# A change to a kernel

A Trainium2 kernel in raw Bass. Each change is traced through the code before it is run; then its result is given, and at the end why.

## The inputs

From the reference program:

~~~python
kernel_name = 'mk_adaln_d2_jaxref_r8_9ef1ff'
~~~

The reference program's inputs, by name, type and shape:

~~~text
L0_attn_x: float32 [2, 1024, 128]
L0_attn_Wq: float32 [128, 128]
L0_attn_bq: float32 [128]
L0_attn_Wl: float32 [128, 32]
L0_attn_bl: float32 [32]
L0_attn_Wk: float32 [32, 128]
L0_attn_bk: float32 [128]
L0_attn_Wv: float32 [32, 128]
L0_attn_bv: float32 [128]
L0_attn_Wo: float32 [128, 128]
L0_attn_bo: float32 [128]
L0_ffn_router_w: float32 [8, 128]
L0_ffn_w1_w: float32 [8, 512, 128]
L0_ffn_w1_b: float32 [8, 512]
L0_ffn_w2_w: float32 [8, 128, 512]
L0_ffn_w2_b: float32 [8, 128]
L0_ffn_wg_w: float32 [8, 512, 128]
L0_ffn_wg_b: float32 [8, 512]
L0_c: float32 [2, 128]
L0_wmod: float32 [128, 768]
L1_attn_Wq: float32 [128, 128]
L1_attn_bq: float32 [128]
L1_attn_Wk: float32 [128, 128]
L1_attn_bk: float32 [128]
L1_attn_Wv: float32 [128, 128]
L1_attn_bv: float32 [128]
L1_attn_Wo: float32 [128, 128]
L1_attn_bo: float32 [128]
L1_ffn_shared_w1: float32 [512, 128]
L1_ffn_shared_w2: float32 [128, 512]
L1_ffn_experts_w1: float32 [8, 512, 128]
L1_ffn_experts_w2: float32 [8, 128, 512]
L1_ffn_gate_w: float32 [8, 128]
L1_c: float32 [2, 128]
L1_wmod: float32 [128, 768]
~~~

## The kernel

This version passes the check below. Parts that the changes do not touch are left out, as marked.

~~~python
from contextlib import ExitStack
import numpy as np
import concourse.bass as bass
from concourse import mybir
F32 = mybir.dt.float32
BF16 = mybir.dt.bfloat16
I32 = mybir.dt.int32
ALU = mybir.AluOpType
ACT = mybir.ActivationFunctionType
AX = mybir.AxisListType
P = 128
B, S = 2, 1024
T = B * S
NT = T // P
BT = S // P
HEADS, DH = 16, 8
HG = 4
GB = HEADS // HG
NG = B * GB
LAT = 32
E, FF = 8, 512
FC = FF // P
HALF = 512
NH = T // HALF
PIECES = 3
KR = PIECES * PIECES * DH
KM = KR + PIECES
KD = PIECES * DH
KX = (2 * PIECES - 1) * DH
SCALE = float(DH) ** -0.5
EPS_LN = 1e-5
EPS_NORM = 1e-6
BIG = 1e30
TOP = 2
MT = (TOP * T + E * (P - 1)) // P
RING = 3
AHEAD = 6
ROUND = 12
SAFE_SCORE = 60.0
C_ID, C_BLOCK, C_SEL, C_IOTA = 0, 128, 256, 384
C_HEAD = C_IOTA + NT * E
C_TRI = C_HEAD + HEADS
C_ONES = C_TRI + P
C_ROW = C_ONES + P
C_STEP = C_ROW + P
C_BEFORE = C_STEP + NT
C_PAIR = C_BEFORE + E * E
C_SPARE = C_PAIR + 2 * NT
C_PART = C_SPARE + MT
C_END = C_PART + 1
(V_BQ0, V_BK0, V_BL0, V_BQ1, V_CT) = (0, 1, 2, 3, 4)
V_EPS = V_CT + 2 * B
V_END = V_EPS + 1
R_BV0, R_BKV1, R_BO1 = 0, 128, 384
R_END = 512
(A_WQ0, A_WL0, A_RT0, A_WQ1, A_WKV1, A_WO1, A_RT1) = (0, 128, 160, 168, 296, 552, 680)
A_END = 688
W1_W = 2 * FF
def build(nc, x_in, consts_in, vecs_in, rows_in, attnw_in, lowrank_in, wo0_in, wmod_in, w2b_in, hb_in, up0_in,
          down0_in, shared1_in, exp1_in, out):
    q_scr = nc.dram_tensor("q_pieces", [NG, KD + PIECES, HG * S], BF16, kind="Internal").ap()
    k_scr = nc.dram_tensor("k_pieces", [NG, KX + PIECES, HG * S], BF16, kind="Internal").ap()
    hb_scr = nc.dram_tensor("hidden_bias_pieces", [PIECES, E * 2 * FF], BF16, kind="Internal").ap()
    h_scr = nc.dram_tensor("mixture_in", [T, P], F32, kind="Internal").ap()
    y_scr = [nc.dram_tensor(f"mixture_out{l}", [TOP * T + MT * P, P], F32, kind="Internal").ap() for l in range(2)]
    with ExitStack() as ctx:
        def sb(name, shape, dt=F32):
            return ctx.enter_context(nc.sbuf_tensor(name, shape, dt))
        def ps(name, shape):
            return ctx.enter_context(nc.psum_tensor(name, shape, F32))
        def sem(name):
            return ctx.enter_context(nc.semaphore(name))
        SAB = [ps("bank01", [P, 2 * HALF]), ps("bank23", [P, 2 * HALF])]
        B4, B5, B6, B7 = (ps(f"bank{i}", [P, HALF]) for i in (4, 5, 6, 7))
        consts = sb("consts", [P, C_END])
        ident = consts[:, C_ID:C_ID + P]
        block_mask = consts[:, C_BLOCK:C_BLOCK + P]
        den_sel = consts[:, C_SEL:C_SEL + P]
        iota = consts[:, C_IOTA:C_HEAD].rearrange("p (t e) -> p t e", e=E)
        vecs = sb("vecs", [P, V_END])
        rows = sb("rows", [P, R_END])
        attnw = sb("attnw", [P, A_END])
        lowrank = sb("lowrank", [LAT, 2 * P])
        wo0 = sb("wo0", [P, GB, P])
        wo0g = sb("wo0g", [P, B, GB, P])
        wo1g = sb("wo1g", [P, B, P])
        bo1g = sb("bo1g", [P, B, P])
        w2b = sb("w2b", [E, P])
        ones3 = sb("ones3", [PIECES, P], BF16)[:, :]
# ... lines 90 to 96 left out
        X = sb("X", [P, NT, P])
        hT = sb("hT", [P, T])
        XN = sb("XN", [P, B, BT, P])
        GT = sb("GT", [P, E, NT])
# ... lines 101 to 131 left out
        ACC = R1[:, E * W1_W:E * W1_W + T].rearrange("p (i d) -> p i d", d=P)
# ... lines 133 to 139 left out
        PR = R2[:, :].rearrange("p (n h t) -> p n h t", n=4, h=HG)
        BR = R2[0:PIECES, 0:E * FF].bitcast(BF16).rearrange("p (e w) -> p e w", e=E)
        H = R2[:, 0:2 * FC * HALF].rearrange("p (n f t) -> p n f t", n=2, f=FC)
# ... lines 143 to 147 left out
        KVW = 2 * P + 4
        attn1 = []
        for R in (R3, R2):
            ZQ, TQ, QF = (R[:, i * S:(i + 1) * S] for i in range(3))
            TK, KF = (R[:, i * S:(i + 1) * S].rearrange("p (i d) -> p i d", i=BT) for i in (3, 4))
            KVt = R[:, 5 * S:5 * S + BT * KVW].rearrange("p (i d) -> p i d", i=BT)
            KVB = R[:, 5 * S + BT * KVW:5 * S + BT * KVW + P + HEADS]
            NRM = R[:, 3 * S:3 * S + BT * HEADS].rearrange("p (i h) -> p i h", h=HEADS)
# ... lines 156 to 161 left out
        PV_sb = R4[:, 0:2 * HALF].rearrange("p (n t) -> p n t", n=2)
        den_r = R4[:, 2 * HALF:3 * HALF]
# ... lines 164 to 169 left out
        SQ = R2[:, 6144:8192].rearrange("p (n t) -> p n t", n=2)
# ... lines 171 to 189 left out
        s_kqx = [sem("first_max_rows_even_loaded"), sem("first_max_rows_odd_loaded")]
# ... lines 191 to 193 left out
        s_st, s_ex, s_pv, s_pve, s_den, s_denr, s_at = (sem(n) for n in (
            "scores_ready", "probs_ready", "pv_done", "pv_evacuated", "den_spread", "den_recip", "attn_normed"))
# ... lines 196 to 203 left out
        def both(name):
            return [sem(f"{name}{l}") for l in range(2)]
# ... lines 206 to 216 left out
        SMALL = 4
        WTS = 2
        GI = GB
        ATT_UNITS = 2 * BT
        block = ctx.enter_context(nc.Block())
        @block.sync
        def _(sp):
            def load_x(b):
                sp.dma_start(X[:, b * BT:(b + 1) * BT, :], x_in[b].rearrange("(i p) d -> p i d", p=P)).then_inc(s_x[b], 16)
# ... lines 226 to 240 left out
            def load_products(g, k, signal):
                for turn in range(PIECES):
                    at = slice(turn * KD, (turn + 1) * KD)
                    sp.dma_start(Kb[at, k, :], k_scr[g, turn * DH:turn * DH + KD, :].rearrange("g r t -> (g r) t"))\
                      .then_inc(signal, 16)
                    sp.dma_start(Qb[at, k, :], q_scr[g, 0:KD, :].rearrange("g r t -> (g r) t")).then_inc(signal, 16)
            def load_max_rows(g, k, signal):
                sp.dma_start(Kb[KR:KM, k, :], k_scr[g, KX:KX + PIECES, :].rearrange("g r t -> (g r) t")).then_inc(signal, 16)
                sp.dma_start(Qb[KR:KM, k, :], q_scr[g, KD:KD + PIECES, :].rearrange("g r t -> (g r) t")).then_inc(signal, 16)
# ... lines 250 to 263 left out
            for k in range(2):
                sp.wait_ge(s_kqm[k], 32 * PIECES)
                sp.wait_ge(s_kqx[k], 32)
            sp.wait_ge(s_flag, 1)
            flag = sp.value_load(need_max[0:1, 0:1], min_val=0, max_val=1)
# ... lines 269 to 282 left out
            with sp.Fori(1, NG // 2) as i:
                for k in range(2):
                    sp.wait_ge(s_st, (i * 2 + (k - 1)) * (2 * ATT_UNITS))
                    load_products(bass.ds(i * 2 + k, 1), k, s_kq[k])
                    load_max_rows(bass.ds(i * 2 + k, 1), k, s_kq[k])
            sp.wait_ge(s_st, NG * 2 * ATT_UNITS)
            for e in range(0, E, 2):
                sp.dma_start(W0up[:, e:e + 2, :], up0_in[:, e:e + 2, :]).then_inc(s_w0u, 16)
            sp.wait_ge(s_pv, NG * ATT_UNITS + 4)
            sp.dma_start(W0dn, down0_in).then_inc(s_w0d, 16)
            sp.wait_ge(s_hbs, 16)
# ... lines 294 to 316 left out
        def add_mixture(eng, link, layer, b):
            eng.wait_ge((s_acc0, s_ac)[layer], (B, NH)[layer])
            eng.wait_ge(s_yt[b], 16 * TOP * (layer + 1))
            a, x = ACC[:, b * BT:(b + 1) * BT, :], X[:, b * BT:(b + 1) * BT, :]
            for c in range(TOP):
                y = Yt[:, c, b * BT:(b + 1) * BT, :]
                link(eng.tensor_tensor(y, y, gsel[:, c, b * BT:(b + 1) * BT].unsqueeze(2).to_broadcast([P, BT, P]), ALU.mult))
                link(eng.tensor_tensor(a, a, y, ALU.add))
            link(eng.tensor_tensor(a, a, gmod[:, layer, 1, b, :].unsqueeze(1).to_broadcast([P, BT, P]), ALU.mult))
            eng.tensor_tensor(x, x, a, ALU.add).then_inc(s_res[b], 1)
        @block.gpsimd
        def _(pool):
            count = [0]
            def link(ins):
                count[0] += 1
                ins.then_inc(s_pool, 1)
                pool.wait_ge(s_pool, count[0])
# ... lines 334 to 349 left out
            with pool.Fori(1, NG // 2) as i:
                for k in range(2):
                    pool.wait_ge(s_pv, (i * 2 + (k - 1)) * ATT_UNITS + 4)
                    pool.tensor_copy(Vg[:, k, :, :, 0:DH],
                                     V_all[:, bass.ds(i * 2 + k, 1), :, :, :].rearrange("p g i h d -> p (g i) h d")).then_inc(s_vg, 1)
            for layer in range(2):
                def gather(j):
                    pool.indirect_dma_start(Xg[:, j % AHEAD, :], None, h_scr,
                                            bass.IndirectOffsetOnAxis(tok_i[:, j:j + 1], 0)).then_inc(s_xg[layer][j % AHEAD], 16)
# ... lines 359 to 376 left out
        def _(act):
            act.wait_ge(s_vecs, 16)
            act.activation(silu_c[:, :], vecs[:, V_CT:V_EPS], ACT.Silu).then_inc(s_silu, 1)
            def spread(v):
                act.wait_ge(s_var, v + 1)
                act.activation(sd[:, :], mv[:, :, 1], ACT.Sqrt, bias=vecs[:, V_EPS:V_END]).then_inc(s_sd, 1)
            def modulate(v):
                step, b = divmod(v, B)
                layer, c = divmod(step, 2)
                act.wait_ge(s_tr, v + 1)
                for half in range(2):
                    last = act.activation(hT[:, b * S + half * HALF:b * S + (half + 1) * HALF], (B6, B7)[half][:, :],
                                          ACT.Identity, scale=modc[:, layer, 3 * c + 1, b:b + 1],
                                          bias=modc[:, layer, 3 * c, b:b + 1])
                last.then_inc(s_ht, 1)
            def latent(b):
                for half in range(2):
                    act.wait_ge(s_lat, 2 * b + half + 1)
                    act.activation(lat[b][:, half * HALF:(half + 1) * HALF], (B4, B5)[half][0:LAT, :], ACT.Identity,
                                   bias=vecs[0:LAT, V_BL0:V_BL0 + 1]).then_inc(s_latsb, 1)
            def first_piece(b, n):
                act.wait_ge((s_qmm, s_kmm)[n], b + 1)
                bias = vecs[:, V_BQ0 + n:V_BQ0 + n + 1]
                act.activation(pieces[:, b, n, 0, :], SAB[n][:, :], ACT.Identity, bias=bias)
                if b:
                    act.wait_ge(s_nb, 2 * n + 2)
                act.activation(SQ[:, n, :], SAB[n][:, :], ACT.Square, bias=bias).then_inc(s_sq, 1)
            spread(0)
            modulate(0)
            latent(0)
            spread(1)
            first_piece(0, 0)
            modulate(1)
            first_piece(0, 1)
            latent(1)
            first_piece(1, 0)
            first_piece(1, 1)
            act.wait_ge(s_rowmm, 1)
            act.activation(gmod[:, :, 0:2].rearrange("p l k b d -> p l (k b d)"),
                           SAB[0][:, :].rearrange("p (l w) -> p l w", l=2), ACT.Copy).then_inc(s_row, 1)
            act.wait_ge(s_flag, 1)
            flag = act.value_load(need_max[0:1, 0:1], min_val=0, max_val=1)
            with act.If(flag != 0):
                for k in range(2):
                    act.sem_inc(s_scr2[k], 16)
                with act.Fori(0, NG // 2) as i:
                    for k in range(2):
                        act.wait_ge(s_m3, i * 2 + k + 1)
                        act.dma_start(q_scr[bass.ds(i * 2 + k, 1), KD:KD + PIECES, :].rearrange("g r (x t) -> (g x) r t", t=P),
                                      m3[:, k, :, :]).then_inc(s_scr2[k], 16)
            act.sem_inc(s_ex, 2)
            with act.Fori(0, NG // GI) as i:
                for v in range(GI * ATT_UNITS):
                    n = i * (GI * ATT_UNITS) + v
                    for pair in range(2):
                        act.wait_ge(s_st, n * 2 + (pair + 1))
                        act.wait_ge(s_pv, n + 1)
                        act.activation(PR[:, v % 4, 2 * pair:2 * pair + 2, :], SAB[pair][:, :].rearrange("p (h t) -> p h t", h=2),
                                       ACT.Exp, scale=SCALE).then_inc(s_ex, 1)
            def gate_exp(layer):
                act.wait_ge(s_gx, layer + 1)
                if layer == 0:
                    act.activation(gate_w[:, 1], gate_w[:, 0], ACT.Exp).then_inc(s_ge, 1)
                else:
                    act.activation(gate_s[:, 5], gate_s[:, 4], ACT.Exp).then_inc(s_ge, 1)
            def expert_tiles(layer):
                def unit(j, k):
                    act.wait_ge(s_g[layer], j + 1)
                    if layer == 0:
                        act.activation(act_out[:, k % 2, :], (SAB[0][:, 0:HALF], B4[:, :])[k % 2], ACT.Gelu).then_inc(s_ga[0], 1)
                    else:
                        act.activation(hid[:, k % 2, :], SAB[0][:, (k % 2) * HALF:(k % 2 + 1) * HALF], ACT.Silu)\
                           .then_inc(s_hh[1], 1)
# ... lines 450 to 458 left out
            for b in range(B):
# ... lines 460 to 462 left out
                for half in range(2):
                    last = act.activation(ACC[:, b * BT + half * BT // 2:b * BT + (half + 1) * BT // 2, :],
                                          (B4, B5)[half][:, :].rearrange("p (i d) -> p i d", d=P), ACT.Copy)
                last.then_inc(s_acc0, 1)
            expert_tiles(0)
            def q_features(b):
                ZQ, TQ = attn1[b][:2]
                act.wait_ge(s_q1, b + 1)
                act.activation(ZQ, SAB[0][:, :], ACT.Relu, bias=vecs[:, V_BQ1:V_BQ1 + 1])
                act.activation(TQ, SAB[0][:, :], ACT.Exp, bias=vecs[:, V_BQ1:V_BQ1 + 1]).then_inc(s_qe, 1)
            def k_features(b):
                TK, KF, KVt = attn1[b][3:6]
                act.wait_ge(s_kvt, b + 1)
                act.activation(TK, KVt[:, :, 0:P], ACT.Exp)
                act.activation(KF, KVt[:, :, 0:P], ACT.Relu).then_inc(s_ke, 1)
            def attention_out(b):
                act.wait_ge(s_ott, b + 1)
                for half in range(2):
                    last = act.activation(attn1[b][1][:, half * HALF:(half + 1) * HALF], (B4, B5)[half][:, :], ACT.Copy)
                last.then_inc(s_oe, 1)
            spread(2 * B)
# ... lines 484 to 495 left out
            gate_exp(1)
            act.sem_inc(s_y, 2)
            for v in range(NH):
                for f in range(FC):
# ... lines 500 to 506 left out
        def _(dve):
            count = [0]
            def link(ins):
                count[0] += 1
                ins.then_inc(s_dve, 1)
                dve.wait_ge(s_dve, count[0])
# ... lines 513 to 542 left out
            def later_pieces(b, n):
                dve.wait_ge(s_sq, 2 * b + n + 1)
                z = qk32[:, b, n, :]
                stt(out=z, in0=SAB[n][:, :], scalar=vecs[:, V_BQ0 + n:V_BQ0 + n + 1], in1=pieces[:, b, n, 0, :],
                    op0=ALU.add, op1=ALU.subtract).then_inc(s_qk, 1)
                dve.wait_ge(s_qk, 2 * b + n + 1)
                link(copy(pieces[:, b, n, 1, :], z))
                tt(pieces[:, b, n, 2, :], z, pieces[:, b, n, 1, :], ALU.subtract).then_inc(s_pc, 1)
            def values(b):
                for half in range(2):
                    dve.wait_ge(s_vmm, 2 * b + half + 1)
                    for i in range(BT // 2):
                        last = tt(V_all[:, b * GB:(b + 1) * GB, half * BT // 2 + i, :, :],
                                  (B4, B5)[half][:, i * P:(i + 1) * P].rearrange("p (g h d) -> p g h d", g=GB, h=HG),
                                  rows[:, R_BV0:R_BV0 + P].rearrange("p (g h d) -> p g h d", g=GB, h=HG), ALU.add)
                    last.then_inc(s_v, 1)
            dve.wait_ge(s_small, 16 * SMALL)
            for b in range(B):
# ... lines 561 to 563 left out
                for n in range(2):
                    for half in range(2):
                        dve.wait_ge(s_nb, (2 * b + n) * 2 + half + 1)
                        dve.tensor_reduce(norms[:, b, n, half:half + 1], (B6, B7)[half][0:HEADS, :], AX.X,
                                          ALU.max).then_inc(s_nr, 1)
            dve.wait_ge(s_nr, 4 * B)
# ... lines 570 to 579 left out
            dve.wait_ge(s_ntr, 1)
            link(dve.tensor_reduce(worst[:, 0:1], B6[0:1, 0:HEADS], AX.X, ALU.max))
            link(ts(worst[:, 1:2], worst[:, 0:1], (SAFE_SCORE / SCALE) ** 2, None, ALU.is_le))
            ts(need_max[:, :], worst[:, 1:2], -1.0, 1.0, ALU.mult, ALU.add).then_inc(s_flag, 1)
            dve.wait_ge(s_flag, 1)
            flag = dve.value_load(need_max[0:1, 0:1], min_val=0, max_val=1)
            with dve.If(flag != 0):
                dve.sem_inc(s_mred, 2)
                with dve.Fori(0, NG // 2) as i:
                    for k in range(2):
# ... lines 590 to 593 left out
                        dve.wait_ge(s_mtr, g + 1)
                        ts(mneg[:, :], B4[0:HG * BT, 0:P], -1.0, None, ALU.mult).then_inc(s_m3c, 1)
                        dve.wait_ge(s_m3c, g * 5 + 1)
                        dve.wait_ge(s_scr2[k], i * 16 + 16)
# ... lines 598 to 608 left out
                    1.0, None, ALU.add))
            gm = gmod[:, :, 0:2].rearrange("p l k b d -> p l (k b d)")
            gs = gsign.rearrange("p (l w) -> p l w", l=2)
            link(ts(gs, gm, 0.0, None, ALU.is_ge))
            link(ts(gs, gs, 2.0, -1.0, ALU.mult, ALU.add))
            link(stt(out=gm, in0=gm, scalar=-1.0, in1=gm, op0=ALU.mult, op1=ALU.max))
            stt(out=gm, in0=gm, scalar=0.25, in1=gs, op0=ALU.max, op1=ALU.mult).then_inc(s_rows, 1)
            dve.wait_ge(s_rows, 1)
            dve.wait_ge(s_wo0, 16)
            for b in range(B):
                tt(wo0g[:, b], wo0[:, :, :], gmod[:, 0, 0, b, :].unsqueeze(1).to_broadcast([P, GB, P]), ALU.mult).then_inc(s_wog, 1)
                tt(wo1g[:, b], attnw[:, A_WO1:A_WO1 + P], gmod[:, 1, 0, b, :], ALU.mult).then_inc(s_wog, 1)
                link(tt(bo1g[:, b], rows[:, R_BO1:R_BO1 + P], gmod[:, 1, 0, b, :], ALU.mult))
            dve.wait_ge(s_hbs, 16)
            dve.sem_inc(s_pve, 2)
            dve.sem_inc(s_denr, 1)
            with dve.Fori(0, NG // GI) as i:
                for k in range(GI):
                    g = i * GI + k
                    for qh in range(2):
                        r = g * 2 + qh
                        dve.wait_ge(s_pv, r * BT + (BT + 4))
                        copy(PV_sb[:, qh, :], (B4, B5)[qh][:, :]).then_inc(s_pve, 1)
                        dve.wait_ge(s_den, r + 1)
                        dve.reciprocal(den_r[:, :], B6[:, :]).then_inc(s_denr, 1)
                        dve.wait_ge(s_denr, r + 2)
                        tt(At[:, bass.ds(g, 1), qh * HALF:(qh + 1) * HALF].rearrange("p g t -> p (g t)"),
                           PV_sb[:, qh, :], den_r[:, :], ALU.mult).then_inc(s_at, 1)
            def residual(j, banks, bias=None):
                b = j % B
                dve.wait_ge(s_wo, j + 1)
                for half in range(2):
                    x = X[:, b * BT + half * BT // 2:b * BT + (half + 1) * BT // 2, :]
                    last = tt(x, x, banks[half].rearrange("p (i d) -> p i d", d=P), ALU.add)
                if bias is not None:
                    link(last)
                    x = X[:, b * BT:(b + 1) * BT, :]
                    tt(x, x, bias.unsqueeze(1).to_broadcast([P, BT, P]), ALU.add).then_inc(s_r1, 1)
                    dve.wait_ge(s_r1, b + 1)
                else:
                    link(last)
            residual(0, (B4[:, :], B5[:, :]))
            residual(1, (SAB[1][:, 0:HALF], SAB[1][:, HALF:2 * HALF]))
            def wide(col, n=E):
                return col.unsqueeze(2).to_broadcast([P, col.shape[1], n])
            def gates(layer):
                w = [gate_w[:, i] for i in range(12)]
                s = [gate_s[:, i] for i in range(8)]
                dve.wait_ge(s_lg, layer + 1)
                logits = SAB[0][:, 0:NT * E].rearrange("p (t e) -> p t e", e=E)
                if layer == 0:
                    link(dve.tensor_reduce(s[0], logits, AX.X, ALU.max))
                    tt(w[0], logits, wide(s[0]), ALU.subtract).then_inc(s_gx, 1)
                    dve.wait_ge(s_ge, 1)
                    link(dve.tensor_reduce(s[1], w[1], AX.X, ALU.add))
                    link(dve.reciprocal(s[2], s[1]))
                    link(tt(w[3], w[1], wide(s[2]), ALU.mult))
                else:
                    link(copy(w[3], logits))
                link(dve.tensor_reduce(s[3], w[3], AX.X, ALU.max))
                link(tt(w[4], w[3], wide(s[3]), ALU.not_equal))
                link(stt(out=w[4], in0=w[4], scalar=100.0, in1=iota, op0=ALU.mult, op1=ALU.add))
                link(dve.tensor_reduce(s[6], w[4], AX.X, ALU.min))
                link(tt(w[5], iota, wide(s[6]), ALU.is_equal))
                link(stt(out=w[6], in0=w[5], scalar=-BIG, in1=w[3], op0=ALU.mult, op1=ALU.add))
                link(dve.tensor_reduce(s[7], w[6], AX.X, ALU.max))
                link(tt(w[7], w[6], wide(s[7]), ALU.not_equal))
                link(stt(out=w[7], in0=w[7], scalar=100.0, in1=iota, op0=ALU.mult, op1=ALU.add))
                link(dve.tensor_reduce(s[6], w[7], AX.X, ALU.min))
                link(tt(w[8], iota, wide(s[6]), ALU.is_equal))
                tt(w[9], w[5], w[8], ALU.add).then_inc(s_ch, 1)
                if layer == 0:
                    copy(gsel[:, 0, :], s[3])
                    link(copy(gsel[:, 1, :], s[7]))
                    link(tt(w[10], w[5], wide(s[3]), ALU.mult))
                    link(tt(w[11], w[8], wide(s[7]), ALU.mult))
                    tt(GT[:, :, :].rearrange("p e t -> p t e"), w[10], w[11], ALU.add).then_inc(s_gate, 1)
                else:
                    tt(s[4], s[7], s[3], ALU.subtract).then_inc(s_gx, 1)
                    dve.wait_ge(s_ge, 2)
                    link(ts(s[0], s[5], 1.0, None, ALU.add))
                    link(dve.reciprocal(gsel[:, 0, :], s[0]))
                    link(tt(gsel[:, 1, :], s[5], gsel[:, 0, :], ALU.mult))
            def slots(layer):
                w = [gate_w[:, i] for i in range(12)]
                dve.wait_ge(s_cnt, layer + 1)
                before, totals = (B6[:, i * P:(i + 1) * P].rearrange("p (t e) -> p t e", e=E) for i in range(2))
                dve.memset(seen[:, 0, :], 0.0)
                dve.wait_ge(s_gate, 1)
                sums = w[11]
                link(copy(sums, totals))
                for step in range(4):
                    n = 1 << step
                    wider = seen[:, 1:NT + 1, :] if 2 * n == NT else w[10 + step % 2]
                    copy(wider[:, 0:n, :], sums[:, 0:n, :])
                    link(tt(wider[:, n:NT, :], sums[:, n:NT, :], sums[:, 0:NT - n, :], ALU.add))
# ... lines 705 to 736 left out
            def indices(layer):
                dve.wait_ge(s_im, layer + 1)
                lane, pair = B7[:, 0:MT], B7[:, MT:2 * MT]
                link(copy(dst[:, 0, :], pair))
                link(stt(out=dst[:, 1, :], in0=dst[:, 0, :], scalar=float(P), in1=lane, op0=ALU.mult, op1=ALU.add))
                link(ts(dst[:, 0, :], dst[:, 0, :], 0.0, None, ALU.is_equal))
                link(tt(dst[:, 0, :], dst[:, 0, :], consts[:, C_SPARE:C_SPARE + MT], ALU.mult))
                link(stt(out=dst[:, 1, :], in0=dst[:, 1, :], scalar=-float(P), in1=dst[:, 0, :], op0=ALU.add, op1=ALU.add))
                link(copy(dst_i[:, :], dst[:, 1, :]))
                ts(tok_i[:, :], dst_i[:, :], T - 1, None, ALU.bitwise_and).then_inc(s_idx, 1)
            def expert_tiles(layer):
                def turned_in(i, k):
                    dve.wait_ge(s_xt[layer], i * ROUND + (k + 1))
                    copy(XgT[:, k % RING, :], B6[:, 0:P]).then_inc(s_xte[layer], 1)
                def multiply(i, k):
                    dve.wait_ge(s_u[0], i * ROUND + (k + 1))
                    dve.wait_ge(s_ga[0], i * ROUND + (k + 1))
                    tt(hid[:, k % 2, :], (SAB[0][:, HALF:2 * HALF], B5[:, :])[k % 2], act_out[:, k % 2, :],
                       ALU.mult).then_inc(s_hh[0], 1)
                def turned_hidden(i, k):
                    dve.wait_ge(s_hr[layer], i * ROUND + (k + 1))
                    copy(hidT[:, k % 2, :], SAB[1][:, 0:HALF]).then_inc(s_hre[layer], 1)
                def out(i, k):
                    dve.wait_ge(s_dn[layer], i * ROUND + (k + 1))
                    if not isinstance(i, int) or i * ROUND + k >= RING:
                        dve.wait_ge(s_sc[layer][k % RING], i * (ROUND // RING * 16) + k // RING * 16)
                    copy(Yg[:, k % RING, :], SAB[1][:, HALF:HALF + P]).then_inc(s_ys[layer], 1)
                def unit(i, k):
                    j = i * ROUND + k if isinstance(i, int) else ROUND
                    if layer == 0 and j < MT:
                        multiply(i, k)
                    if j >= 2:
                        out(i, k - 2)
                    if 1 <= j < MT + 1:
                        turned_hidden(i, k - 1)
                    if j + 2 < MT:
                        turned_in(i, k + 2)
# ... lines 774 to 790 left out
            def keys_values(b):
                KVt = attn1[b][5]
                dve.wait_ge(s_kv1, b + 1)
                for src, i0, ni in ((SAB[1], 0, 4), (B4, 4, 2), (B5, 6, 2)):
                    last = tt(KVt[:, i0:i0 + ni, 0:2 * P], src[:, :].rearrange("p (i d) -> p i d", d=2 * P),
                              rows[:, R_BKV1:R_BKV1 + 2 * P].unsqueeze(1).to_broadcast([P, ni, 2 * P]), ALU.add)
                last.then_inc(s_kvt, 1)
            def features(b):
                ZQ, TQ, QF = attn1[b][:3]
                dve.wait_ge(s_qe, b + 1)
                stt(out=QF, in0=TQ, scalar=1.0, in1=ZQ, op0=ALU.min, op1=ALU.add).then_inc(s_qf, 1)
            def key_features(b):
                TK, KF = attn1[b][3:5]
                dve.wait_ge(s_ke, b + 1)
                stt(out=KF, in0=TK, scalar=1.0, in1=KF, op0=ALU.min, op1=ALU.add).then_inc(s_kf, 1)
            def own_head(b):
                KVB = attn1[b][6]
                dve.wait_ge(s_kvm, b + 1)
                tt(KVB[:, 0:P], B6[:, 0:P], block_mask, ALU.mult)
                ts(KVB[:, P:P + HEADS], block_mask.rearrange("p (h d) -> p h d", h=HEADS)[:, :, 0], B6[:, P:P + 1], None,
                   ALU.mult).then_inc(s_kvb, 1)
            def normalise(b):
                ZQ, NRM = attn1[b][0], attn1[b][7]
                dve.wait_ge(s_nn, b + 1)
                link(ts(NRM, B7[:, 0:BT * HEADS].rearrange("p (i h) -> p i h", h=HEADS), EPS_NORM, None, ALU.max))
                link(dve.reciprocal(NRM, NRM))
                tt(ZQ.rearrange("p (i h d) -> p i h d", i=BT, h=HEADS),
                   SAB[1][:, :].rearrange("p (i h d) -> p i h d", i=BT, h=HEADS),
                   NRM.unsqueeze(3).to_broadcast([P, BT, HEADS, DH]), ALU.mult).then_inc(s_ot, 1)
# ... lines 820 to 839 left out
            def shared_out(v):
                dve.wait_ge(s_o, v + 1)
                copy(ACC[:, v * (HALF // P):(v + 1) * (HALF // P), :],
                     (B4, B5)[v % 2][:, :].rearrange("p (i d) -> p i d", d=P)).then_inc(s_ac, 1)
            gates(1)
            slots(1)
# ... lines 846 to 853 left out
        def _(pe):
# ... lines 855 to 862 left out
            def turn(v):
                pe.wait_ge(s_xn, v + 1)
                if v:
                    pe.wait_ge(s_ht, v)
                for i in range(BT):
                    last = pe.transpose((B6, B7)[i // 4][:, (i % 4) * P:(i % 4 + 1) * P], XN[:, v % B, i, :], ident)
                last.then_inc(s_tr, 1)
            def latent(b):
                pe.wait_ge(s_ht, b + 1)
                if b:
                    pe.wait_ge(s_v, 2 * b)
                for half in range(2):
                    h = hT[:, b * S + half * HALF:b * S + (half + 1) * HALF]
                    mm((B4, B5)[half][0:LAT, :], attnw[:, A_WL0:A_WL0 + LAT], h, start=True, stop=True).then_inc(s_lat, 1)
            def queries(b):
                if b:
                    pe.wait_ge(s_qk, 2 * b - 1)
                for half in range(2):
                    h = hT[:, b * S + half * HALF:b * S + (half + 1) * HALF]
                    last = mm(SAB[0][:, half * HALF:(half + 1) * HALF], attnw[:, A_WQ0:A_WQ0 + P], h, start=True, stop=True)
                last.then_inc(s_qmm, 1)
            def keys_values(b):
# ... lines 885 to 887 left out
                for half in range(2):
                    last = mm(SAB[1][:, half * HALF:(half + 1) * HALF], lowrank[:, 0:P],
                              lat[b][:, half * HALF:(half + 1) * HALF], start=True, stop=True)
                last.then_inc(s_kmm, 1)
                for half in range(2):
                    for i in range(BT // 2):
                        t = half * BT // 2 + i
                        last = mm((B4, B5)[half][:, i * P:(i + 1) * P], lat[b][:, t * P:(t + 1) * P], lowrank[:, P:2 * P],
                                  start=True, stop=True)
                    last.then_inc(s_vmm, 1)
            def norms_of(b):
                for n in range(2):
                    pe.wait_ge(s_sq, 2 * b + n + 1)
                    for half in range(2):
                        if b or n:
                            pe.wait_ge(s_nr, (2 * b + n - 1) * 2 + half + 1)
                        mm((B6, B7)[half][0:HEADS, :], consts[:, C_HEAD:C_HEAD + HEADS], SQ[:, n, half * HALF:(half + 1) * HALF],
                           start=True, stop=True).then_inc(s_nb, 1)
            pe.wait_ge(s_small, 16 * SMALL)
            pe.wait_ge(s_wts, 16 * WTS)
# ... lines 908 to 921 left out
            for l in range(2):
                for kind, c in enumerate((2, 5, 4, 3)):
                    for b in range(B):
                        o = ((l * 2 + kind % 2) * B + b) * P
                        last = mm(SAB[kind // 2][:, o:o + P], silu_cb[:, l * B + b, :], wmod[:, l, c * P:(c + 1) * P],
                                  start=True, stop=True)
            last.then_inc(s_rowmm, 1)
            pe.wait_ge(s_nt, 1)
            pe.transpose(B6[0:1, 0:HEADS], norm_s[:, 0:1], ident[0:HEADS, 0:HEADS]).then_inc(s_ntr, 1)
            pe.wait_ge(s_row, 2)
            pe.wait_ge(s_v, 2 * B)
            pe.wait_ge(s_flag, 1)
            flag = pe.value_load(need_max[0:1, 0:1], min_val=0, max_val=1)
            with pe.If(flag != 0):
                with pe.Fori(0, NG // 2) as i:
                    for k in range(2):
                        g = i * 2 + k
                        pe.wait_ge(s_kqm[k], (i + 1) * (32 * PIECES))
                        for item in range(HG * BT):
                            h, qt = divmod(item, BT)
                            pe.wait_ge(s_mred, g * (HG * BT) + (item + 1))
                            for half in range(2):
                                last = mm(SAB[item % 2][:, half * HALF:(half + 1) * HALF],
                                          Qb[0:KR, k, h * S + qt * P:h * S + (qt + 1) * P],
                                          Kb[0:KR, k, h * S + half * HALF:h * S + (half + 1) * HALF], start=True, stop=True)
                            last.then_inc(s_mm, 1)
                        pe.wait_ge(s_mred, g * (HG * BT) + (HG * BT + 2))
                        pe.transpose(B4[0:HG * BT, 0:P], mx[:, k, :], ident).then_inc(s_mtr, 1)
            with pe.Fori(0, NG // GI) as i:
                def spread_den(r):
                    pe.wait_ge(s_pve, i * (2 * GI) + (r + 3))
                    pe.wait_ge(s_denr, i * (2 * GI) + (r + 1))
                    mm(B6[:, :], den_sel, PV_sb[:, r % 2, :], start=True, stop=True).then_inc(s_den, 1)
                for v in range(GI * ATT_UNITS + 1):
                    if v < GI * ATT_UNITS:
                        k, qh, kt = v // ATT_UNITS, v // BT % 2, v % BT
                        if v % ATT_UNITS == 0:
                            pe.wait_ge(s_kq[k % 2], (i * (GI // 2) + (k // 2 + 1)) * (32 * (PIECES + 1)))
                        for pair in range(2):
                            pe.wait_ge(s_ex, i * (2 * GI * ATT_UNITS) + (2 * v + pair + 1))
                            for h in (2 * pair, 2 * pair + 1):
                                last = mm(SAB[pair][:, (h % 2) * HALF:(h % 2 + 1) * HALF],
                                          Kb[0:KM, k % 2, h * S + kt * P:h * S + (kt + 1) * P],
                                          Qb[0:KM, k % 2, h * S + qh * HALF:h * S + (qh + 1) * HALF], start=True, stop=True)
                            last.then_inc(s_st, 1)
                    if v:
                        u = v - 1
                        k, qh, kt = u // ATT_UNITS, u // BT % 2, u % BT
                        if u % ATT_UNITS == 0:
                            pe.wait_ge(s_vg, i * GI + (k + 1))
                        if kt == 0:
                            pe.wait_ge(s_pve, i * (2 * GI) + (u // BT + 1))
                        pe.wait_ge(s_ex, i * (2 * GI * ATT_UNITS) + (2 * u + 4))
                        for h in range(HG):
                            last = mm((B4, B5)[qh][32 * h:32 * h + 32, :], Vg[:, k % 2, kt, h, :], PR[:, u % 4, h, :],
                                      start=(kt == 0), stop=(kt == BT - 1))
                        last.then_inc(s_pv, 1)
                        if kt == 1 and u >= BT:
                            spread_den(u // BT - 1)
                spread_den(GI * ATT_UNITS // BT - 1)
            pe.wait_ge(s_wog, 2 * B)
            for b in range(B):
                pe.wait_ge(s_at, 2 * GB * (b + 1))
                for t in range(BT):
                    bank = ((B4, B5) if b == 0 else (SAB[1][:, 0:HALF], SAB[1][:, HALF:2 * HALF]))[t // 4]
                    for g in range(GB):
                        last = mm(bank[:, (t % 4) * P:(t % 4 + 1) * P], At[:, b * GB + g, t * P:(t + 1) * P],
                                  wo0g[:, b, g, :], start=(g == 0), stop=(g == GB - 1))
                last.then_inc(s_wo, 1)
            def router(layer, b):
                pe.wait_ge(s_ht, (2 * layer + 1) * B + b + 1)
                for t in range(b * BT, (b + 1) * BT):
                    c = (A_RT0, A_RT1)[layer]
                    last = mm(SAB[0][:, t * E:(t + 1) * E], hT[:, t * P:(t + 1) * P], attnw[:, c:c + E],
                              start=True, stop=True)
                if b == B - 1:
                    last.then_inc(s_lg, 1)
            def count_pairs(layer):
                pe.wait_ge(s_ch, layer + 1)
                pe.wait_ge(s_ht, (2 * layer + 2) * B)
                for n, c in enumerate((C_TRI, C_ONES)):
                    last = mm(B6[:, n * P:(n + 1) * P], consts[:, c:c + P], gate_w[:, 9].rearrange("p t e -> p (t e)"),
                              start=True, stop=True)
                last.then_inc(s_cnt, 1)
            def invert_slots(layer):
                pe.wait_ge(s_oh, layer + 1)
                for n in range(TOP * NT):
                    last = mm(B7[:, 0:2 * MT], is_lane[:, n, :], in_tile[:, n, :, :].rearrange("p w j -> p (w j)"),
                              start=(n == 0), stop=(n == TOP * NT - 1))
                last.then_inc(s_im, 1)
            def expert_tiles(layer):
# ... lines 1013 to 1015 left out
                def load_expert(i, k):
                    return pe.value_load(tile_i[0:1, bass.ds(i * ROUND + k, 1)], min_val=0, max_val=E - 1)
                def turn_in(i, k):
                    pe.wait_ge(s_xg[layer][k % AHEAD], i * (ROUND // AHEAD * 16) + (k // AHEAD + 1) * 16)
                    if not isinstance(i, int) or i * ROUND + k:
                        pe.wait_ge(s_xte[layer], i * ROUND + k)
                    pe.transpose(B6[:, 0:P], Xg[:, k % AHEAD, :], ident).then_inc(s_xt[layer], 1)
                def up_products(i, k):
                    e = expert[k % ROUND] = load_expert(i, k)
# ... lines 1025 to 1027 left out
                    if layer == 0:
                        banks = ((SAB[0][:, 0:HALF], SAB[0][:, HALF:2 * HALF]), (B4[:, :], B5[:, :]))[k % 2]
                    else:
                        banks = (SAB[0][:, (k % 2) * HALF:(k % 2 + 1) * HALF],)
                    for n, bank in enumerate(banks):
                        if layer == 0:
                            mm(bank, ones3, BR[:, bass.ds(e, 1), n * FF:(n + 1) * FF].rearrange("p e w -> p (e w)"),
                               start=True, stop=False)
                        mm(bank, XgT[:, k % RING, :], up[:, bass.ds(e, 1), n * FF:(n + 1) * FF].rearrange("p e w -> p (e w)"),
                           start=(layer == 1), stop=True).then_inc((s_g, s_u)[n][layer], 1)
                def down_product(i, k):
                    pe.wait_ge(s_hre[layer], i * ROUND + (k + 1))
                    if not isinstance(i, int) or i * ROUND + k:
                        pe.wait_ge(s_ys[layer], i * ROUND + k)
                    for f in range(FC):
                        last = mm(SAB[1][:, HALF:HALF + P], hidT[:, k % 2, f * P:(f + 1) * P],
                                  down[:, bass.ds(expert[k % ROUND], 1), o + f * P:o + (f + 1) * P].rearrange("p e w -> p (e w)"),
                                  start=(f == 0), stop=(f == FC - 1))
                    last.then_inc(s_dn[layer], 1)
                def turn_hidden(i, k):
                    pe.wait_ge(s_hh[layer], i * ROUND + (k + 1))
                    for f in range(FC):
                        last = pe.transpose(SAB[1][:, f * P:(f + 1) * P], hid[:, k % 2, f * P:(f + 1) * P], ident)
                    last.then_inc(s_hr[layer], 1)
                def unit(i, k):
                    j = i * ROUND + k if isinstance(i, int) else ROUND
                    if j < MT:
                        up_products(i, k)
                    if j >= 2:
                        down_product(i, k - 2)
                    if 1 <= j < MT + 1:
                        turn_hidden(i, k - 1)
                    if j + 2 < MT:
                        turn_in(i, k + 2)
# ... lines 1062 to 1100 left out
            def queries(b):
                pe.wait_ge(s_ht, 2 * B + b + 1)
                if b:
                    pe.wait_ge(s_qe, b)
                for half in range(2):
                    last = mm(SAB[0][:, half * HALF:(half + 1) * HALF], attnw[:, A_WQ1:A_WQ1 + P],
                              hT[:, b * S + half * HALF:b * S + (half + 1) * HALF], start=True, stop=True)
                last.then_inc(s_q1, 1)
            def keys_values(b):
                if b:
                    pe.wait_ge(s_oe, b)
                for t in range(BT):
                    dst = SAB[1][:, t * 2 * P:(t + 1) * 2 * P] if t < 4 else (B4, B5)[(t - 4) // 2][:, (t % 2) * 2 * P:(t % 2 + 1) * 2 * P]
                    last = mm(dst, hT[:, b * S + t * P:b * S + (t + 1) * P], attnw[:, A_WKV1:A_WKV1 + 2 * P],
                              start=True, stop=True)
                last.then_inc(s_kv1, 1)
            def sum_keys_values(b):
                KF, KVt = attn1[b][4:6]
                pe.wait_ge(s_kf, b + 1)
                for t in range(BT):
                    last = mm(B6[:, 0:P + 1], KF[:, t, :], KVt[:, t, P:2 * P + 1], start=(t == 0), stop=(t == BT - 1))
                last.then_inc(s_kvm, 1)
            def outputs(b):
                QF, KVB = attn1[b][2], attn1[b][6]
                pe.wait_ge(s_kvb, b + 1)
                pe.wait_ge(s_qf, b + 1)
                for t in range(BT):
                    mm(SAB[1][:, t * P:(t + 1) * P], QF[:, t * P:(t + 1) * P], KVB[:, 0:P], start=True, stop=True)
                    last = mm(B7[:, t * HEADS:(t + 1) * HEADS], QF[:, t * P:(t + 1) * P], KVB[:, P:P + HEADS],
                              start=True, stop=True)
                last.then_inc(s_nn, 1)
            def turn_outputs(b):
                pe.wait_ge(s_ot, b + 1)
                for t in range(BT):
                    last = pe.transpose((B4, B5)[t // 4][:, (t % 4) * P:(t % 4 + 1) * P], attn1[b][0][:, t * P:(t + 1) * P],
                                        ident)
                last.then_inc(s_ott, 1)
            def project(b):
                pe.wait_ge(s_oe, b + 1)
                pe.wait_ge(s_qe, B)
                if b:
                    pe.wait_ge(s_r1, b)
                for t in range(BT):
                    last = mm(SAB[0][:, t * P:(t + 1) * P], attn1[b][1][:, t * P:(t + 1) * P], wo1g[:, b, :],
                              start=True, stop=True)
                last.then_inc(s_wo, 1)
# ... lines 1147 to 1164 left out
            def shared_up(v, f):
                pe.wait_ge(s_y, v * FC + f + 1)
                mm(SAB[0][:, (f % 2) * HALF:(f % 2 + 1) * HALF], Wsh[:, f * P:(f + 1) * P], hT[:, v * HALF:(v + 1) * HALF],
                   start=True, stop=True).then_inc(s_gm, 1)
            def shared_down(v, t):
                if t == 0:
                    pe.wait_ge(s_y, v * FC + FC + 2)
                    if v >= 2:
                        pe.wait_ge(s_ac, v - 1)
                for f in range(FC):
                    last = mm((B4, B5)[v % 2][:, t * P:(t + 1) * P], H[:, v % 2, f, t * P:(t + 1) * P],
                              Wsh[:, FF + f * P:FF + (f + 1) * P], start=(f == 0), stop=(f == FC - 1))
                if t == HALF // P - 1:
                    last.then_inc(s_o, 1)
# ... lines 1179 to 1192 left out
def kernel(**inputs):
# ... lines 1194 to 1202 left out
    consts[:, C_IOTA:C_HEAD] = np.tile(np.arange(E), NT)
# ... lines 1204 to 1212 left out
    def turned(w):
        return w.reshape(w.shape[:-1] + (GB, HG, DH)).swapaxes(-1, -2).reshape(w.shape)
# ... lines 1215 to 1233 left out
    def up(w):
        return w.transpose(0, 2, 1)
    def down(w):
        return w.transpose(0, 2, 1).reshape(-1, FC, P, P).transpose(0, 2, 1, 3).reshape(-1, P, FF)
    def by_lane(w):
        return w.transpose(1, 0, 2)
# ... lines 1240 to 1246 left out
    for name, x in (("x", a["L0_attn_x"]), ("consts", consts), ("vecs", vecs), ("rows", rows), ("attnw", attnw),
# ... lines 1248 to 1251 left out
        args.append(nc.dram_tensor(name + "_dram", x.shape, mybir.dt.from_np(x.dtype), kind="ExternalInput").ap())
    out = nc.dram_tensor("out_dram", (B, S, P), F32, kind="ExternalOutput").ap()
# ... lines 1254 to 1257 left out
~~~

## The check

Each version is built for the chip and then run in the instruction-level simulator with its race detector on. The run must end, and the outputs must be finite and agree with the reference within bounds. A version can fail by a data race, a semaphore race, a deadlock, NaN or inf, wrong values, a read of memory that it has not written, or a refusal by the build. The simulator fills memory that was never written with NaN and refuses most reads of bytes that still belong to an earlier tile.

## Change 1, to the kernel above

~~~diff
--- before.py
+++ after.py
@@ -70,8 +70,9 @@
             return ctx.enter_context(nc.psum_tensor(name, shape, F32))
         def sem(name):
             return ctx.enter_context(nc.semaphore(name))
-        SAB = [ps("bank01", [P, 2 * HALF]), ps("bank23", [P, 2 * HALF])]
-        B4, B5, B6, B7 = (ps(f"bank{i}", [P, HALF]) for i in (4, 5, 6, 7))
+        SAB = [ps(f"bank{i}{i + 1}", [P, 2 * HALF]) for i in (0, 2, 6)]
+        B4, B5 = (ps(f"bank{i}", [P, HALF]) for i in (4, 5))
+        B6, B7 = (SAB[2][:, i * HALF:(i + 1) * HALF] for i in range(2))
         consts = sb("consts", [P, C_END])
         ident = consts[:, C_ID:C_ID + P]
         block_mask = consts[:, C_BLOCK:C_BLOCK + P]
@@ -418,20 +419,21 @@
             flag = act.value_load(need_max[0:1, 0:1], min_val=0, max_val=1)
             with act.If(flag != 0):
                 for k in range(2):
+                    act.wait_ge(s_kqx[k], 32)
                     act.sem_inc(s_scr2[k], 16)
                 with act.Fori(0, NG // 2) as i:
                     for k in range(2):
                         act.wait_ge(s_m3, i * 2 + k + 1)
                         act.dma_start(q_scr[bass.ds(i * 2 + k, 1), KD:KD + PIECES, :].rearrange("g r (x t) -> (g x) r t", t=P),
                                       m3[:, k, :, :]).then_inc(s_scr2[k], 16)
-            act.sem_inc(s_ex, 2)
+            act.sem_inc(s_ex, 3)
             with act.Fori(0, NG // GI) as i:
                 for v in range(GI * ATT_UNITS):
                     n = i * (GI * ATT_UNITS) + v
                     for pair in range(2):
                         act.wait_ge(s_st, n * 2 + (pair + 1))
                         act.wait_ge(s_pv, n + 1)
-                        act.activation(PR[:, v % 4, 2 * pair:2 * pair + 2, :], SAB[pair][:, :].rearrange("p (h t) -> p h t", h=2),
+                        act.activation(PR[:, v % 4, 2 * pair:2 * pair + 2, :], SAB[(2 * v + pair) % 3][:, :].rearrange("p (h t) -> p h t", h=2),
                                        ACT.Exp, scale=SCALE).then_inc(s_ex, 1)
             def gate_exp(layer):
                 act.wait_ge(s_gx, layer + 1)
@@ -621,7 +623,7 @@
                 link(tt(bo1g[:, b], rows[:, R_BO1:R_BO1 + P], gmod[:, 1, 0, b, :], ALU.mult))
             dve.wait_ge(s_hbs, 16)
             dve.sem_inc(s_pve, 2)
-            dve.sem_inc(s_denr, 1)
+            dve.sem_inc(s_denr, 2)
             with dve.Fori(0, NG // GI) as i:
                 for k in range(GI):
                     g = i * GI + k
@@ -630,8 +632,8 @@
                         dve.wait_ge(s_pv, r * BT + (BT + 4))
                         copy(PV_sb[:, qh, :], (B4, B5)[qh][:, :]).then_inc(s_pve, 1)
                         dve.wait_ge(s_den, r + 1)
-                        dve.reciprocal(den_r[:, :], B6[:, :]).then_inc(s_denr, 1)
-                        dve.wait_ge(s_denr, r + 2)
+                        dve.reciprocal(den_r[:, :], (B4, B5)[qh][:, :]).then_inc(s_denr, 1)
+                        dve.wait_ge(s_denr, r + 3)
                         tt(At[:, bass.ds(g, 1), qh * HALF:(qh + 1) * HALF].rearrange("p g t -> p (g t)"),
                            PV_sb[:, qh, :], den_r[:, :], ALU.mult).then_inc(s_at, 1)
             def residual(j, banks, bias=None):
@@ -950,17 +952,17 @@
             with pe.Fori(0, NG // GI) as i:
                 def spread_den(r):
                     pe.wait_ge(s_pve, i * (2 * GI) + (r + 3))
-                    pe.wait_ge(s_denr, i * (2 * GI) + (r + 1))
-                    mm(B6[:, :], den_sel, PV_sb[:, r % 2, :], start=True, stop=True).then_inc(s_den, 1)
+                    mm((B4, B5)[r % 2][:, :], den_sel, PV_sb[:, r % 2, :], start=True, stop=True).then_inc(s_den, 1)
                 for v in range(GI * ATT_UNITS + 1):
                     if v < GI * ATT_UNITS:
                         k, qh, kt = v // ATT_UNITS, v // BT % 2, v % BT
                         if v % ATT_UNITS == 0:
                             pe.wait_ge(s_kq[k % 2], (i * (GI // 2) + (k // 2 + 1)) * (32 * (PIECES + 1)))
                         for pair in range(2):
-                            pe.wait_ge(s_ex, i * (2 * GI * ATT_UNITS) + (2 * v + pair + 1))
+                            n = 2 * v + pair
+                            pe.wait_ge(s_ex, i * (2 * GI * ATT_UNITS) + ((2, 3, 1)[n] if n < 3 else n + 1))
                             for h in (2 * pair, 2 * pair + 1):
-                                last = mm(SAB[pair][:, (h % 2) * HALF:(h % 2 + 1) * HALF],
+                                last = mm(SAB[n % 3][:, (h % 2) * HALF:(h % 2 + 1) * HALF],
                                           Kb[0:KM, k % 2, h * S + kt * P:h * S + (kt + 1) * P],
                                           Qb[0:KM, k % 2, h * S + qh * HALF:h * S + (qh + 1) * HALF], start=True, stop=True)
                             last.then_inc(s_st, 1)
@@ -970,8 +972,8 @@
                         if u % ATT_UNITS == 0:
                             pe.wait_ge(s_vg, i * GI + (k + 1))
                         if kt == 0:
-                            pe.wait_ge(s_pve, i * (2 * GI) + (u // BT + 1))
-                        pe.wait_ge(s_ex, i * (2 * GI * ATT_UNITS) + (2 * u + 4))
+                            pe.wait_ge(s_denr, i * (2 * GI) + (u // BT + 1))
+                        pe.wait_ge(s_ex, i * (2 * GI * ATT_UNITS) + (2 * u + 5))
                         for h in range(HG):
                             last = mm((B4, B5)[qh][32 * h:32 * h + 32, :], Vg[:, k % 2, kt, h, :], PR[:, u % 4, h, :],
                                       start=(kt == 0), stop=(kt == BT - 1))
~~~

### Trace

1. The hunks in order.
 - Allocation: `SAB` becomes three 2-bank PSUM tensors ("bank01", "bank23", "bank67"). `B6`, `B7` become column views of `SAB[2]`; `B4`, `B5` stay tensors.
 - ACT, flag branch: a new `act.wait_ge(s_kqx[k], 32)` stands before `sem_inc(s_scr2[k], 16)`.
 - ACT, attention: the base of `s_ex` goes from 2 to 3, and Exp reads `SAB[(2 * v + pair) % 3]`.
 - DVE: the base of `s_denr` goes from 1 to 2. The reciprocal reads `(B4, B5)[qh]` in place of B6, and its wait becomes `r + 3`.
 - PE `spread_den`: the `s_denr` wait goes, and the output is `(B4, B5)[r % 2]`.
 - PE scores: ring of three, with wait values `(2, 3, 1)[n] if n < 3 else n + 1`.
 - PE PV: the `kt == 0` wait moves from `s_pve` to `s_denr`, and the `s_ex` offset goes from 4 to 5.

2. Allocation. PSUM has 8 banks of 2 KiB per partition. Three tensors of 4 KiB and two of 2 KiB make 16 KiB, which fits exactly. Each 512-column half still lies in one bank. `B6[:, :]`, `B6[0:1, 0:HEADS]` and `B7[:, 0:MT]` slice an access pattern, as `ident[0:HEADS, 0:HEADS]` already does. The physical bank order differs from the names, but no printed line depends on it. This closes.

3. The flag branch. Could the new wait on `s_kqx` hang? Sync waits `sp.wait_ge(s_kqx[k], 32)` before its own `s_flag` wait and outside any If, so the first max-row loads do not hang on ACT's branch. The issuing lines are left out (250 to 263), but the sync wait shows that 32 must come without the branch. The wait only delays later writes to `q_scr`. It closes.

4. Ring of three, constants. GI = GB = 2, BT = 8, ATT_UNITS = 16, NG = 4. Hence two trips of i, each with v = 0..31 and 64 score units. After c Exps, `s_ex` = 3 + c.
 - Trip 0: units 0, 1, 2 wait for 2, 3, 1, all met by the base. Unit 3 into `SAB[0]` waits for 4, so c = 1 and unit 0 has been read. Unit 30 waits for 31, so c = 28 and units 0..27 are done, which includes the last user 27. Unit 63 waits for 64, so c = 61 and unit 60 is done.
 - Trip 1: local unit 0 uses `SAB[0]`, whose last user was local 63 (63 % 3 = 0). It waits for 64 + 2 = 66, so c = 63, which does not cover unit 63. Is that a race?

5. Following that question: v runs to 32 in trip 0, and at v = 32 PE handles u = 31 with `pe.wait_ge(s_ex, ... (2 * u + 5))` = 67, so c = 64. All 64 Exps of trip 0 are complete before PE enters trip 1. The smaller values 66, 67, 65 are then already met. The suspicion closes on the PV wait. That wait also orders the final Exps before any later PE write to `SAB[2]`.

6. PV and PR. For u, `2 * u + 5` gives c = 2u + 2, meaning both halves of `PR[:, u % 4]` are written. ACT's `s_pv` wait for PR reuse is unchanged. PE issues units 2v and 2v+1 before PV v-1, and ACT needs only `s_st` and an old PV, so no cycle appears.

7. First writes of `SAB[2]` at unit 2. Its former readers are ACT in `modulate`, DVE in the norm reductions, and DVE in the `worst` reduction of B6. PE waited for `s_flag`, which follows the `s_nr` wait and the linked `worst` reduction. `norms_of` and `turn` are ordered on the ACT side by `s_ht`, and `s_row` comes from later in ACT's program. No other engine touches B6 inside the attention loop. This closes.

8. Denominator path inside the loop. Rounds r = 0..7 alternate B4, B5. `spread_den(r)` waits for `s_pve` >= r + 3 with base 2, so copy r is done before the bank is overwritten. DVE then waits `s_den` >= r + 1, reads the same bank and increments `s_denr`. The next PV into that bank is round r + 2: its wait `(u // BT + 1)` is r + 3 globally, so with base 2 reciprocal r is complete.
 - Round 0 waits for 1: the base supplies it, after DVE's earlier reads of B4.
 - Round 4 (trip 1, u = 0) waits for 5: reciprocals 0..2 are done, and 2 was the last on B4.
 - Round 5 waits for 6: reciprocal 3 is done.
 - `den_r` is read after `s_denr` >= r + 3, hence r + 1 reciprocals. Correct.
 - `PV_sb[:, qh]` at round r is overwritten after DVE waited for `s_den` of r - 2. Correct.

9. The exit of the loop. Rounds 6 and 7 have no following PV, so who waits for their reciprocals before PE reuses B4 and B5? The last loop instruction is `spread_den(GI * ATT_UNITS // BT - 1)` with local r = 3, global 7. It writes the whole of B5. PE then runs `pe.wait_ge(s_wog, 2 * B)`, met before attention on DVE, and `pe.wait_ge(s_at, 2 * GB * (b + 1))`, which for b = 0 is 4. `s_at` gets one increment per round, so 4 is reached after round 3, long before.

 PE next writes `bank = (B4, B5)[t // 4]`: t = 0..3 go to B4, t = 4..7 to B5.

10. B4 at that point: reciprocal 6 reads B4. `spread_den` of round 7 waited for `s_pve` = 10, so copy 7 is complete. DVE issued it after reciprocal 6 and after `dve.wait_ge(s_denr, 6 + 3)`. B4 is therefore free.

11. B5 at that point: DVE does `dve.wait_ge(s_den, 8)` and then `dve.reciprocal(den_r[:, :], (B4, B5)[qh][:, :])` on B5. It starts only after the last `spread_den`. Between that matmul and the `t = 4` matmul into B5, PE executes only the `s_wog` and `s_at` >= 4 waits. Neither depends on reciprocal 7 (`s_denr` = 10) or on `s_at` = 8. The write of B5 and the read of B5 are unordered. Before the change the reciprocal read B6, which PE did not rewrite here, and the `s_pve` wait alone had covered B4 and B5.

 Eight matmuls into B4 come in between, so the read may finish first by timing, but nothing enforces it. The Trainium skill's PSUM page says simultaneous access by two engines to one bank and quadrant is a collision and that the hardware does not arbitrate.

12. Other candidates. For b = 1 the banks are halves of `SAB[1]`, whose Exps were all waited for in step 5. `turn` into B6 is after the `s_xn` chain and those same Exps. Hidden waits on `s_ex` or `s_denr` in left-out lines cannot be judged, but the printed PE, ACT and DVE attention lines are complete.

13. Weighing. The three-slot ring is sound through the PV wait, and the denominator banks are guarded within and between trips. The exit is not guarded: the output projection of b = 0 overwrites B5 while the last reciprocal may still read it. The missing order holds on every schedule, and no hang precedes it. The forecast is a data race on B5, between PE's projection matmul and DVE's reciprocal.

Verdict before the run: it fails with a data race (chance of passing: 5 in 100).

### Result

The version failed with a data race.

~~~text
PsumBankConflict: PSUM bank conflict (core 0): PE WRITE(bank5) and the earlier DVE READ(bank5) both use PSUM bank 7, partitions 0-31, and nothing orders them: the earlier instruction is DVE instruction #157 and engine PE is only synchronized with DVE instructions through #156.
Prior Instruction I-2860 : DVE Reciprocal wait:S[den_spread]>=R[DVE_tmp_2857] out=[dt.float32@R4_set+1024:[[2560, 128], [1, 512]]] in=[dt.float32@bank5_set:[[512, 128], [1, 512]]]  update:S[den_recip]++1
Current Instruction I-5452 :  PE Matmult out=[dt.float32@bank5_set:[[512, 128], [1, 128]]] in=[dt.float32@wo0g_set:[[1024, 128], [1, 128]], dt.float32@R1_set+512:[[10240, 128], [1, 128]]] start_tensor_calc=True stop_tensor_calc=False tile_size=(128, 128) tile_position=(0, 0) 
~~~

## Trying a fix

Step 11 found this fault: `bank5` is its B5, the DVE Reciprocal after the `den_spread` wait is reciprocal 7, and the Matmult reading `wo0g_set` is the projection. DVE #157 lies beyond PE's synchronized #156. The repair makes PE wait for `s_denr` = 2 + 2 * NG = 10.

~~~diff
--- before.py
+++ after.py
@@ -983,4 +983,5 @@
                 spread_den(GI * ATT_UNITS // BT - 1)
             pe.wait_ge(s_wog, 2 * B)
+            pe.wait_ge(s_denr, 2 * NG + 2)
             for b in range(B):
                 pe.wait_ge(s_at, 2 * GB * (b + 1))
~~~

The base of 2 and eight reciprocals bring `s_denr` to exactly 10, so the first projection matmul follows reciprocal 7. The last `spread_den` is already queued ahead of the wait, and DVE needs nothing later from PE, so no cycle arises. `SAB[1]` is covered by the final PV wait. The remaining risk is a left-out line that rests on the old `s_denr` base or bank use, or a second fault hidden by this one. Chance of passing: 88 in 100.

The patched version passed the check.

The wait orders reciprocal 15 before PE's projection writes, and the check passes; no chip ran it. The patch cures the fault. It also holds back the `t` = 0..3 matmuls into B4, which need no such wait; a wait at `t == 4` of b = 0 would keep that overlap. "2 + 2 * NG = 10", "reciprocal 7" and "eight reciprocals" are false: `HEADS // HG` is 16 // 4, NG is 8, and sixteen reciprocals bring `s_denr` to 18.

## Why change 1 failed

The rule comes from the PSUM page and from the check: accesses of two engines to one bank and quadrant need an order. In the first kernel the reciprocal read B6, which this projection does not write, and the wait on `s_pve` in `spread_den` covered the copies, then the last DVE reads of B4 and B5.

A chip would be exposed too: the page says that colliding reads mostly return wrong data. Whether the two overlap after sixteen matmuls was not run.

The trace in hindsight. The forecast of the trace was right: a data race on B5. Step 11 decided it: neither PE wait before the `t = 4` write covers the last reciprocal.

Step 4 is false in its count: `HEADS // HG` is 16 // 4, so GB = GI = 4 and NG = 8. Each of the two trips has v = 0..63 and 128 score units. Score unit 0 of trip 1 then waits for 130, so 127 Exps, which cover unit 126, the last in `SAB[0]`: the doubt that step 4 raised does not arise.

Steps 5 and 8 to 11 carry the wrong count, though their conclusions hold. The last PV wait of trip 0 is 131, not 67; the rounds are 0..15 and trip 1 opens with round 8; PE waits for `s_at` >= 8 before the b = 0 projection; and sixteen matmuls into B4, not eight, precede the write of B5. Copy 15 brings `s_pve` to 18. The try took over the wrong count in its prose, but its patch writes `2 * NG + 2`, which the code evaluates rightly.

Step 3 took the first max-row loads from sync's waits, since their issue is left out. The patched version keeps the three-slot score ring and the order of the denominator steps inside the loop, and the check found nothing against them.

To carry over. When a read moves to another PSUM bank inside a loop, check the bank's next writer after the loop as well: an earlier wait that covered the old reader of that bank, here the copy, does not cover a new one issued after the instruction that the wait counts.
